# A change to a kernel

A Trainium2 kernel in raw Bass. Each change is traced through the code before it is run; then its result is given, and at the end why.

## The inputs

From the reference program:

~~~python
kernel_name = 'mk_early_fusion_d2_tok_img768_r4_3fa488'
~~~

The reference program's inputs, by name, type and shape:

~~~text
x: float32 [16, 1, 224, 224]
txt: float32 [16, 128, 192]
L0_tok_W: float32 [192, 256]
L0_attn_W_A: float32 [192, 12]
L0_attn_W_V: float32 [192, 192]
L0_attn_W_proj: float32 [192, 192]
L0_attn_b_proj: float32 [192]
L0_ffn_in_weight: float32 [768, 192]
L0_ffn_in_bias: float32 [768]
L0_ffn_out_weight: float32 [768, 192]
L1_attn_sc_token: float32 [1, 196, 192]
L1_attn_W_qkv: float32 [192, 576]
L1_attn_W_proj: float32 [192, 192]
L1_attn_b_proj: float32 [192]
L1_ffn_w_router: float32 [4, 192]
L1_ffn_gamma1: float32 [192]
L1_ffn_beta1: float32 [192]
L1_ffn_w1: float32 [1344, 192]
L1_ffn_b1: float32 [1344]
L1_ffn_w2: float32 [384, 960]
L1_ffn_b2: float32 [384]
~~~

## The kernel

This version passes the check below. Parts that the changes do not touch are left out, as marked.

~~~python
import numpy as np
import concourse.bass as bass
from concourse import mybir
from contextlib import ExitStack
B = 16
IMG, TXT, SC = 196, 128, 196
N = IMG + TXT
C = 192
P, T = 108, 3
KC = 96
KP = 128
H, D = 12, 16
NK1 = N + SC
TK1, KT1 = P, 5
LAST1 = NK1 - (KT1 - 1) * TK1
TK2, KT2 = P, T
FH = 768
FT = FH // 128
E, CAP = 4, N // 2
SCK = (128, C - 128)
PAD = 8 * ((CAP + 7) // 8) - CAP
ROUNDS = (CAP + PAD) // 8
NF = N // 2 + 1
FW = 82
SCALE = float(D) ** -0.5
Q_PARTS = (0, 0, 0, 1, 1, 2)
K_PARTS = (0, 1, 2, 0, 1, 0)
GROUPS = 3
# ... lines 29 to 45 stand in the diff
    "inv_0.1 inv_1.0 inv_1.1 s r proj_0.0 proj_0.1 proj_1 s ln2_0 a",
)
OFF_1 = {"den": -1, "recip": -1, "spread": -1, "norm": -1, "proj4": -1, "ln4": -1, "hx": -1, "t4": -1, "t5": -1,
         "log": -1, "exp": -1, "prob": -1, "prt": -1, "v": 0, "pack2": 0, "hab": 0,
         "t2": 1, "hid": 1, "out": 1, "hc": 1, "ln3": 1, "t3": 1, "qk": 1, "todram": 1, "pack0": 1, "pack1": 1,
         "tok": 2, "hb": 2, "ln1": 2, "t1": 2, "zv": 2, "val": 2, "zs": 2, "zt": 2, "dft": 2, "of": 2, "inv": 2,
         "proj": 2, "ln2_0": 2, "ln2": 1, "xload": 3}
ORDER_2 = (
    "a m m m v_0.0 s m p den m s m pack2 v_0.1 m m s scale0 v_1.0 m scale1",
    "p spread0 s m s m m s s qk0 s spread1 s recip qk1 p r a s s todram qk2",
    "a s",
    "m m m s p s m out_0.0 yload s m m m s a s s norm m m p m out_0.1",
    "out_0.2 m s m out_0.3 s s pack0 a",
    "r p out_1.0 s out_1.1 s s a",
    "fin_0.0 s s m a s s p m",
    "fin_0.1 s s a m s s m fin_1.0 s m s p m m s hold end hid0 hid1 pack1 m m m s tload hid2 p m m",
    "a hid3 r hid4 hid5",
)
OFF_2 = {"den": -1, "recip": -1, "spread": -1, "norm": -1, "fin": -1, "end": -1, "v": 0, "out": 0, "pack2": 0,
         "tload": 0, "hold": -1, "yload": 2, "scale": 1, "qk": 1, "hid": 1, "todram": 1, "pack0": 1, "pack1": 1}
BY_DVE = ("zt", "inv", "proj", "out", "proj4", "log", "prt", "fin", "qk")
BY_ACT = ("tok", "t1", "zv", "val", "dft", "t2", "hid", "t3", "v", "t4", "t5")
def has(i, lo, hi):
    return not isinstance(i, int) or lo <= i <= hi
def stem(name):
    return name.rstrip("0123456789").rstrip("_") if name[:2] != "ln" else name[:3]
def number(name):
    tail = name[len(name.rstrip("0123456789")):]
    return int(tail) if tail else 0
def base(step):
    return step if step in BY_DVE + BY_ACT else stem(step)
class Signal:
    def __init__(self, sem, per, primed=1, first=0):
        self.sem, self.per, self.primed, self.first, self.passed = sem, per, primed, first, 0
    def at(self, i, n):
        return (i + self.primed) * self.per + n
class Ring:
    def __init__(self, name, banks, uses, signal, first):
        self.banks, self.nb, self.side, self.shared = banks, banks.shape[1], 0, ()
        self.start = {use: u for u, (use, _) in enumerate(uses)}
        self.uses = [who for _, who in uses]
# ... lines 87 to 92 left out
    def skip(self, eng, who, i, use):
        u = self.start[use]
        if who == "pe":
# ... lines 96 to 98 left out
            eng.sem_inc(self.full.sem, 1)
        elif self.uses[u] == who:
            s = self.free[who]
            eng.wait_ge(s.sem, s.at(i, self.uses[:u].count(who)))
            eng.sem_inc(s.sem, 1)
# ... lines 104 to 123 left out
    def at(self, i, use):
        return self.banks[:, self.side if self.sharing(i) else self.start[use] % self.nb, :]
# ... lines 126 to 130 left out
class Attention:
    def __init__(self, name, kt, rows, halves, values, order, offsets, lin, mps, signal, first):
# ... lines 133 to 140 left out
        for slot, words in enumerate(order):
# ... lines 142 to 144 left out
            for word in words.split():
                step, _, part = word.partition(".")
                offset = offsets.get(step, offsets.get(base(step)))
# ... lines 148 to 165 left out
                else:
                    self.items.append(("step", step, int(part or 0)))
                    self.parts[step] = int(part or 0) + 1
                    if base(step) in BY_DVE + BY_ACT and not int(part or 0):
                        lin_uses.append((step, "dve" if base(step) in BY_DVE else "act"))
# ... lines 171 to 174 left out
        self.lin_end = sum(kind == "step" and what in self.lin.start and not part for kind, what, part in self.items[:self.end])
# ... lines 176 to 193 left out
    def live(self, item, i):
        kind, what, _ = item
        if kind == "p":
            return False
        if kind == "step":
# ... lines 199 to 202 left out
def build(nc, A):
    fp32, bf16, i32 = mybir.dt.float32, mybir.dt.bfloat16, mybir.dt.int32
    ALU, ACT, AX = mybir.AluOpType, mybir.ActivationFunctionType, mybir.AxisListType
    ctx = ExitStack()
    with ctx:
        def sb(name, shape, dt=fp32):
            return ctx.enter_context(nc.sbuf_tensor(name, shape, dt))
        primed = []
        def signal(name, per=1, prime=1, first=0):
            s = Signal(ctx.enter_context(nc.semaphore(name)), per, prime - first, first)
            if per and prime:
                primed.append(s)
            return s
# ... lines 216 to 219 left out
        b_p0 = sb("b_p0", [P, C])
        w_in = sb("w_in", [KP, 2, FH])
        b_in = sb("b_in", [128, FT])
        w_out = sb("w_out", [128, FT, C])
        w_qkv = sb("w_qkv", [KP, 2, 3 * C])
        w_p1 = sb("w_p1", [128, GROUPS, C])
        b_p1 = sb("b_p1", [P, C])
        w_r = sb("w_r", [KC, 2, E])
        gamma = sb("gamma", [KC, 2])
        beta = sb("beta", [KC, 2])
        w_1 = sb("w_1", [KP, 2, FH + 3 * C])
        w_2 = sb("w_2", [128, FT, C])
        w_2a = sb("w_2a", [128, GROUPS, C])
        b_2 = sb("b_2", [P, 2, C])
        ident = sb("ident", [128, 128])
        identb = sb("identb", [128, 128], bf16)
        dft = sb("dft", [KP, T, 2, 2, FW])
        idft = sb("idft", [KP, 2, 2, N // 2])
        cum = sb("cum", [B * E, B * E])
        cum8 = sb("cum8", [B * E, B * 8])
        dsm = sb("dsm", [P, 36])
        drec = sb("drec", [P, 36])
        bc = sb("bc", [128, GROUPS, N])
        pT = sb("pT", [128, 2, IMG])
        hin = sb("hin", [P, T, C])
        hb = sb("hb", [P, T, C])
        h = sb("h", [P, T, C])
        xn1 = sb("xn1", [P, T, C])
# ... lines 248 to 257 stand in the diff
        nmz = sb("nmz", [H, 1])
        zsum = sb("zsum", [H, 1])
        zrec = sb("zrec", [H, 1])
        zexp = sb("zexp", [H, N])
        vz = sb("vz", [KP, T, C + H])
        vf = sb("vf", [FW, 2, 2, C + H])
        ta = sb("ta", [FW, 2, C])
        of = sb("of", [KP, 2, 2, C])
        aT = sb("aT", [KP, 2, N])
        even = sb("even", [KC, 2, N // 2])
        g = sb("g", [128, FT, N])
        piece = sb("piece", [KP, 3, 3, N], bf16)
        rest = sb("rest", [KP, 3, N])
        qpack = sb("qpack", [KP, H, N], bf16)
        kpack = sb("kpack", [KP, H, NK1], bf16)
        v1 = sb("v1", [KP, KT1, H, 32])
        mxh = sb("mxh", [P, 4, T, 2])
        mx = sb("mx", [P, T, 4])
        mr = sb("mr", [P, T, 4])
        mp = sb("mp", [P, T, 3, 4], bf16)
        mT = sb("mT", [12, N], bf16)
        prob = sb("prob", [128, NP, N])
        av = sb("av", [128, GROUPS, N])
        ha = sb("ha", [P, T, C])
        hc = sb("hc", [P, T, C])
        hab = sb("hab", [P, T, C])
        xna = sb("xna", [P, T, C])
        xn5 = sb("xn5", [P, T, C])
# ... lines 286 to 291 left out
        hx = sb("hx", [P, T, C])
# ... lines 293 to 330 left out
        def item(eng, who, i, att, quad, sums, maxima, rows, step, entry):
# ... lines 332 to 349 left out
            elif kind == "p":
                if isinstance(i, int) and i in PICKED[att is two]:
                    step("p", 0, 0, "p", None, i)
            elif what == "shared":
                if isinstance(i, int) and i == -1:
                    step(what, 0, 0, what, None, i)
            else:
                j = i + att.offsets[what if what in att.offsets else base(what)]
                if has(j, 0, B - 1):
                    step(base(what), number(what), part, what, j, i)
                elif what in att.lin.start and not part:
                    att.lin.skip(eng, who, i, what)
        def iteration(eng, who, i, att, quad, sums, maxima, rows, step):
            for n, entry in enumerate(att.items):
                first, last = (isinstance(i, int) and i == k for k in (att.first_pass, B))
                if not (first and n < att.begin or last and n >= att.end):
                    item(eng, who, i, att, quad, sums, maxima, rows, step, entry)
        def woven(i):
            def held(entry):
                kind, what, _ = entry
                if i == B - 1:
                    return kind == "m" and what[0] == 0 and ("r", 2, 0) not in passed
                return kind == "a" and what == two.kt - 1 and not any(x[1] == "proj4_1" for x in passed)
# ... lines 373 to 381 left out
            return order + [(two, x) for _, x in rest]
# ... lines 383 to 393 left out
                run(i)
                after.get(i, nothing)()
            with eng.Fori(1, PICKED[0][0]) as i:
                run(i)
            after.get(PICKED[0][0] - 1, nothing)()
            for i in range(PICKED[0][0], B - 1):
                run(i)
                after.get(i, nothing)()
        def second_loop(eng, run, after):
            for i in PICKED[1]:
                run(i)
                after.get(i, nothing)()
            with eng.Fori(PICKED[1][-1] + 1, B - 2) as i:
                run(i)
            for i in range(B - 2, B + 1):
                run(i)
        def nothing(*_):
            pass
        def comes_first(att, j):
            return att is two and isinstance(j, int) and j == 0
        loads_first, loads, setup_dve, setup_pe, setup_act, setup_pool, sc_first, sc_rest, sc_mid, sc_pieces, sc_scr, sc_pack = (
            signal(n, 0) for n in ("loads_first", "loads", "setup_dve", "setup_pe", "setup_act", "setup_pool", "sc_first",
                                   "sc_rest", "sc_mid", "sc_pieces", "sc_scr", "sc_pack"))
        x_in = signal("x_in", 48, prime=0)
        hb_ready = signal("hb_ready")
        hab_ready = signal("hab_ready")
        hc_ready = signal("hc_ready")
        ln1_done = signal("ln1_done")
# ... lines 422 to 427 stand in the diff
        even_ready = signal("even_ready", 2)
        lg_ready = signal("lg_ready")
        pe_ready = signal("pe_ready")
        pr_ready = signal("pr_ready")
        hx_ready = signal("hx_ready")
        spilled = signal("spilled", 48)
        picks_in = signal("picks_in", 0)
        picked = signal("picked", 0)
        picks_out = signal("picks_out", 0)
        pick_sums = signal("pick_sums", 0)
        pick_step = signal("pick_step", 0)
        moe_in = signal("moe_in", 96)
        tail_in = signal("tail_in", 32)
        yT_ready = signal("yT_ready", 2)
        fin_ready = signal("fin_ready")
        stored = signal("stored", 16)
# ... lines 444 to 450 stand in the diff
        LOADS = [
            (w_in, A["w_in"]), (b_in, A["b_in"]), (w_qkv, A["w_qkv"]), (w_out, A["w_out"]),
            (w_r, A["w_r"]), (gamma, A["gamma"]), (beta, A["beta"]), (w_p1, A["w_p1"]), (w_1, A["w_1"]),
            (cum, A["cum"]), (cum8, A["cum8"])]
        HALF = B * E // 2
        NFIRST, NLOAD = len(FIRST) + 1, len(LOADS) + 7
        w_2s = prob[:, 0:6, 0:C]
        w_2as = prob[:, 6:9, 0:C]
        def tiles2(bank):
            return bank.rearrange("p (t c) -> p t c", t=2)[:, :, 0:C]
        @block.sync
        def _(sp):
            for s in primed:
                sp.sem_inc(s.sem, s.at(s.first, 0) + s.passed)
            for dst, src in FIRST:
                sp.dma_start(dst.ap(), src).then_inc(loads_first.sem, 16)
            sp.dma_start(b_p0[:, :], A["b_p0"].partition_broadcast(P)).then_inc(loads_first.sem, 16)
            for dst, src in LOADS[:4]:
                sp.dma_start(dst.ap(), src).then_inc(loads.sem, 16)
            sp.dma_start(xS[0:KC, :, N:NK1], A["sc"]).then_inc(loads.sem, 16)
            for dst, src in LOADS[4:]:
                sp.dma_start(dst.ap(), src).then_inc(loads.sem, 16)
            sp.dma_start(w_2[:, :, :], A["w_2"][:, 0]).then_inc(loads.sem, 16)
            sp.dma_start(w_2s, A["w_2"][:, 1]).then_inc(loads.sem, 16)
            sp.dma_start(w_2a[:, :, :], A["w_2a"][0]).then_inc(loads.sem, 16)
            sp.dma_start(w_2as, A["w_2a"][1]).then_inc(loads.sem, 16)
            sp.dma_start(b_p1[:, :], A["b_p1"].partition_broadcast(P)).then_inc(loads.sem, 16)
            sp.dma_start(b_2[:, :, :], A["b_2"].partition_broadcast(P)).then_inc(loads.sem, 16)
            def shared_keys():
                sp.wait_ge(setup_pool.sem, MEMSETS_POOL)
# ... lines 481 to 502 left out
            def pack(att, j, q):
                sp.wait_ge(att.scr_in.sem, att.scr_in.at(j, 128))
                sp.sem_inc(gate_sp.sem)
# ... lines 506 to 514 left out
            def denominators(att, name, k, j):
                if name == "den":
# ... lines 517 to 527 left out
                else:
# ... lines 529 to 532 left out
                    for hd in range(4):
                        sp.dma_start(bc[32 * hd:32 * hd + D, :, :], rec_d[hd].partition_broadcast(D)).then_inc(att.bc_in.sem, 16)
            def first_step(name, k, c, what, j, i):
# ... lines 536 to 539 left out
                elif name in ("den", "spread"):
# ... lines 541 to 543 left out
                elif name == "hx":
                    sp.wait_ge(hx_ready.sem, hx_ready.at(j, 1))
                    sp.dma_start(hx_d[j], hx[:, :, :]).then_inc(spilled.sem, 16)
                elif name == "prt":
                    front.emptied(sp, i, "prt")
                    sp.sem_inc(gate_sp.sem)
                    sp.dma_start(pr_d[bass.ds(j * E, E), :], prT[:, :]).then_inc(spilled.sem, 16)
                elif name == "t5" and k == 1:
                    front.emptied(sp, i, "t5_1")
# ... lines 553 to 570 left out
            def second_step(name, k, c, what, j, i):
# ... lines 572 to 575 left out
                elif name == "todram":
                    to_dram(two, j)
                elif name in ("den", "spread"):
                    denominators(two, name, k, j)
                elif name == "pack":
                    pack(two, j, k)
                elif name == "end":
                    sp.wait_ge(fin_ready.sem, fin_ready.at(j, 1))
                    sp.dma_start(A["out"][j].rearrange("(t p) c -> p t c", p=P), fin[:, :, :]).then_inc(stored.sem, 16)
                elif name == "tload":
                    sp.wait_ge(fin_ready.sem, fin_ready.at(j - 1, 1))
                    sp.dma_start(gm8[:, :, :], gm_d[:, :, bass.ds(j * 8, 8)]).then_inc(tail_in.sem, 16)
                    sp.dma_start(hxb[:, :, :], hx_d[j]).then_inc(tail_in.sem, 16)
            none = (nothing,) * 4
            first_loop(sp, lambda i: iteration(sp, "sp", i, one, *none, first_step),
                       {PICKED[0][0] - 1: lambda: fetch_picks(0), PICKED[0][-1]: begin_second})
            turn(sp, lambda i, x: item(sp, "sp", i, one, *none, first_step, x), lambda i, x: item(sp, "sp", i, two, *none, second_step, x))
            fetch_picks(1)
            second_loop(sp, lambda i: iteration(sp, "sp", i, two, *none, second_step), {PICKED[1][-1]: lambda: store_picks(1)})
            sp.wait_ge(stored.sem, stored.at(B - 1, 16))
        @block.gpsimd
        def _(pool):
            def load_x(j):
                pool.dma_start(pT[:, :, :], A["x"][j]).then_inc(x_in.sem, 16)
                pool.dma_start(hin[IMG - P:P, 1, :], A["txt"][j, 0:2 * P - IMG, :]).then_inc(x_in.sem, 16)
                pool.dma_start(hin[:, 2, :], A["txt"][j, 2 * P - IMG:TXT, :]).then_inc(x_in.sem, 16)
            load_x(0)
            for n, (x, value) in enumerate(((of[64:KP, :, :, :], 0.0), (xS[KC:KP, :, :], 0.0), (v1[:, :, :, :], 0.0),
# ... lines 604 to 610 stand in the diff
            pool.wait_ge(setup_pool.sem, MEMSETS_POOL)
            def shared_pieces():
                for m, p in enumerate(SCK):
                    pool.wait_ge(sc_rest.sem, m + 1)
                    nc.gpsimd.tensor_copy(piece[0:p, m, 1, 0:SC], rest[0:p, m, 0:SC]).then_inc(sc_mid.sem, 1)
                    pool.wait_ge(sc_mid.sem, m + 1)
                    nc.gpsimd.tensor_tensor(piece[0:p, m, 2, 0:SC], rest[0:p, m, 0:SC], piece[0:p, m, 1, 0:SC],
                                            ALU.subtract).then_inc(sc_pieces.sem, 1)
            def both_layers():
                pool.wait_ge(loads.sem, 16 * NLOAD)
                nc.gpsimd.tensor_tensor(w_2[:, :, :], w_2[:, :, :], w_2s, ALU.add).then_inc(setup_pool.sem, 1)
                nc.gpsimd.tensor_tensor(w_2a[:, :, :], w_2a[:, :, :], w_2as, ALU.add).then_inc(setup_pool.sem, 1)
                nc.gpsimd.tensor_tensor(b_2[:, 0], b_2[:, 0], b_2[:, 1], ALU.add).then_inc(setup_pool.sem, 1)
                pool.wait_ge(setup_pool.sem, SETUP_POOL - 1)
                nc.gpsimd.memset(prob[KC:KP, :, :], 0.0).then_inc(setup_pool.sem, 1)
                pool.wait_ge(setup_pool.sem, SETUP_POOL)
            def parts(att, ring, j, i, m):
                ring.emptied(pool, i, f"qk{m}")
                pool.wait_ge(att.scr_in.sem, att.scr_in.at(j, 0))
                if comes_first(att, j):
                    pool.wait_ge(one.scr_in.sem, one.scr_in.at(B - 1, 128))
                pool.sem_inc(gate_pool.sem)
                nc.gpsimd.tensor_copy(piece[:, m, 1, :], rest[:, m, :]).then_inc(att.second.sem, 1)
# ... lines 634 to 643 stand in the diff
                    pool.wait_ge(hb_ready.sem, hb_ready.at(j - 1, 1))
                    pool.sem_inc(gate_pool.sem)
                    load_x(j)
                elif name == "hx":
                    pool.wait_ge(ln4_done.sem, ln4_done.at(j, 1))
                    pool.wait_ge(spilled.sem, spilled.at(j, 0))
                    nc.gpsimd.tensor_tensor(hx[:, :, :], ha[:, :, :], xna[:, :, :], ALU.add).then_inc(hx_ready.sem, 1)
                elif name == "hab":
                    front.emptied(pool, i, "proj4_1")
                    pool.wait_ge(hc_ready.sem, hc_ready.at(j, 1))
                    for t in range(T):
                        done = nc.gpsimd.tensor_tensor(hab[:, t, :], hc[:, t, :], b_p1[:, :], ALU.add)
                    done.then_inc(hab_ready.sem, 1)
                elif name == "hc":
                    front.emptied(pool, i, "out_1")
                    pool.wait_ge(hab_ready.sem, hab_ready.at(j - 1, 1))
                    pool.sem_inc(gate_pool.sem)
                    nc.gpsimd.tensor_copy(hc[:, :, :], h[:, :, :]).then_inc(hc_ready.sem, 1)
                elif name == "hb":
                    if isinstance(i, int) and i == -2:
                        pool.wait_ge(loads_first.sem, 16 * NFIRST)
                    else:
                        front.emptied(pool, i - 1, "proj_1")
                    front.emptied(pool, i, "tok")
                    pool.wait_ge(x_in.sem, x_in.at(j, 48))
                    for t in range(T):
                        done = nc.gpsimd.tensor_tensor(hb[:, t, :], hin[:, t, :], b_p0[:, :], ALU.add)
                    done.then_inc(hb_ready.sem, 1)
                elif name == "qk":
                    parts(one, front, j, i, k)
            def second_step(name, k, c, what, j, i):
                if name == "qk":
                    parts(two, moe, j, i, k)
                elif name == "hold":
# ... lines 678 to 681 left out
                    pool.sem_inc(gate_pool.sem)
# ... lines 683 to 689 left out
        def _(act):
            def shared_keys():
# ... lines 692 to 694 left out
                act.wait_ge(setup_pool.sem, MEMSETS_POOL)
# ... lines 696 to 699 left out
            def transposed(ring, i, what, dst, k):
                ring.filled(act, i, what)
                nc.scalar.copy(dst[0:KC, k, 0:N], ring.at(i, what)[0:KC, 0:N]).then_inc(ring.free["act"].sem, 1)
# ... lines 703 to 723 left out
            def by_two(ring, i, what, k, dst):
                tiles = slice(0, 2) if k == 0 else slice(2, 3)
                ring.filled(act, i, what)
                nc.scalar.copy(dst[0:P, tiles, 0:C], tiles2(ring.at(i, what))[0:P, 0:2 - k]).then_inc(ring.free["act"].sem, 1)
            def first_step(name, k, c, what, j, i):
# ... lines 729 to 733 left out
                if name == "tok":
# ... lines 735 to 737 left out
                    nc.scalar.copy(hin[:, 0, :], b[0:P, 0, :])
                    nc.scalar.copy(hin[0:IMG - P, 1, :], b[0:IMG - P, 1, :]).then_inc(front.free["act"].sem, 1)
# ... lines 740 to 751 left out
                elif name == "zv":
                    act.wait_ge(nmz_ready.sem, nmz_ready.at(j, 1))
                    nc.scalar.activation(zexp[:, :], front.at(i, "zv")[0:H, 0:N], ACT.Exp, bias=nmz[:, 0:1],
# ... lines 755 to 767 left out
                elif name == "exp":
# ... lines 769 to 787 left out
            def quad(att, i, n):
                if att is one and isinstance(i, int) and i == 0 and n == 0:
                    act.wait_ge(setup_pool.sem, SETUP_POOL)
# ... lines 791 to 797 left out
            def sums(att, j, i, slot):
                if slot % att.kt == att.kt - 1:
                    q = slot // att.kt
                    act.wait_ge(att.summed.sem, att.summed.at(j, 4 * (slot + 1)))
                    if q == 0 and att is one:
                        att.lin.emptied(act, i, "proj4_1")
                    elif q == 0:
                        act.wait_ge(att.normed.sem, att.normed.at(i - 1, 1))
                        if comes_first(att, j):
                            front.emptied(act, B, "proj4_1")
# ... lines 808 to 815 left out
                act.dma_start(qpack[6 * D:6 * D + 3, 4 * q:4 * q + 4, :], mT[:, :]).then_inc(att.rows_in.sem, 16)
            first_loop(act, lambda i: iteration(act, "act", i, one, quad, sums, nothing, rows, first_step),
                       {-2: lambda: act.wait_ge(loads.sem, 16 * NLOAD)})
            turn(act, lambda i, x: item(act, "act", i, one, quad, sums, nothing, rows, first_step, x),
                 lambda i, x: item(act, "act", i, two, quad, sums, nothing, rows, second_step, x))
            second_loop(act, lambda i: iteration(act, "act", i, two, quad, sums, nothing, rows, second_step), {})
        @block.vector
        def _(dve):
            for x in (xT1[KC:KP, :, :], aT[KC:KP, :, :], vz[KC:KP, :, :], xT2[KC:KP, :, :], qpack[KC:KP, :, :], cntb[:, :, :],
                      selall[:, :], gateall[:, :], work[:, :]):
                nc.vector.memset(x, 0.0).then_inc(setup_dve.sem, 1)
            dve.wait_ge(setup_dve.sem, SETUP_DVE - 1)
            def shared_keys():
                dve.wait_ge(loads_first.sem, 16 * NFIRST)
                nc.vector.tensor_copy(identb[:, :], ident[:, :]).then_inc(setup_dve.sem, 1)
                for m, p in enumerate(SCK):
                    dve.wait_ge(sc_first.sem, m + 1)
                    nc.vector.tensor_tensor(rest[0:p, m, 0:SC], mps[0:p, m, 0:SC], piece[0:p, m, 0, 0:SC],
                                            ALU.subtract).then_inc(sc_rest.sem, 1)
            links = [0]
            def link(ins):
                links[0] += 1
                ins.then_inc(dve_link.sem, 1)
                dve.wait_ge(dve_link.sem, links[0])
            def restart():
                links[0] = 0
                dve.sem_clear(dve_link.sem)
            def statistics(src):
# ... lines 844 to 879 stand in the diff
                nc.vector.tensor_tensor(dst[:, t, :], tiles2(ring.at(i, what))[0:P, 0:2 - k, :], add[:, t, :],
                                        ALU.add).then_inc(ring.free["dve"].sem, 1)
            def rests(att, ring, j, i, what, m):
                ring.filled(dve, i, what)
                dve.wait_ge(att.first.sem, att.first.at(j, m + 1))
                if att is one and isinstance(j, int) and j == 0:
                    dve.wait_ge(sc_pieces.sem, 2)
                if comes_first(att, j):
                    dve.wait_ge(one.third.sem, one.third.at(B - 1, 3))
                dve.wait_ge(att.third.sem, att.third.at(j - 1, m + 1))
                nc.vector.tensor_tensor(rest[:, m, :], ring.at(i, what)[:, 0:N], piece[:, m, 0, :],
                                        ALU.subtract).then_inc(ring.free["dve"].sem, 1)
            def invert(att, j):
                dve.wait_ge(att.den_in.sem, att.den_in.at(j, 16))
                dve.wait_ge(att.rec_out.sem, att.rec_out.at(j - 1, 16))
                if comes_first(att, j):
                    dve.wait_ge(one.rec_out.sem, one.rec_out.at(B - 1, 16))
                nc.vector.reciprocal(drec[:, :], dsm[:, :]).then_inc(att.inverted.sem, 1)
            def normalise(att, j, nav):
                dve.wait_ge(att.bc_in.sem, att.bc_in.at(j, 64))
                for x, q0, q1 in nav:
                    done = nc.vector.tensor_tensor(x, av[:, q0:q1, :], bc[:, q0:q1, :], ALU.mult)
                done.then_inc(att.normed.sem, 1)
            turns = [0, 0]
            def pick(k):
                half = slice(HALF * k, HALF * (k + 1))
                at, turns[k] = turns[k], turns[k] + 1
                if at == 0:
                    dve.wait_ge(picks_in.sem, 16 * (k + 1))
                    nc.vector.memset(work[half, N:], 2.0)
                    nc.vector.tensor_copy(work[half, 0:N], pall[half, :]).then_inc(pick_step.sem, 1)
                if at >= 2 * ROUNDS:
                    return
                dve.wait_ge(pick_step.sem, (2 * ROUNDS + 1) * k + at + 1)
                if at % 2 == 0:
                    nc.vector.max(top8[half, :], work[half, :]).then_inc(pick_step.sem, 1)
                else:
                    nc.vector.match_replace(work[half, :], top8[half, :], work[half, :], -1.0).then_inc(pick_step.sem, 1)
            def first_step(name, k, c, what, j, i):
                free = front.free["dve"].sem
                if name == "shared":
                    shared_keys()
                    return
                if c != one.parts[what] - 1:
                    return
                if name == "p":
                    pick(0)
                elif name == "ln1":
# ... lines 928 to 942 stand in the diff
                                            negate=True).then_inc(nmz_ready.sem, 1)
                elif name == "zs":
                    front.emptied(dve, i, "zv")
                    link(nc.vector.reciprocal(zrec[:, :], zsum[:, :]))
                    nc.vector.tensor_scalar(zexp[:, :], zexp[:, :], zrec[:, 0:1], 1.0 / N, ALU.mult,
                                            ALU.mult).then_inc(zs_ready.sem, 1)
                elif name == "zt":
                    front.filled(dve, i, "zt")
                    nc.vector.tensor_copy(vz[0:P, :, C:C + H], front.at(i, "zt")[0:P, 0:T * H]
                                          .rearrange("p (t h) -> p t h", t=T)).then_inc(free, 1)
                elif name == "of":
                    front.emptied(dve, i, "dft_1")
                    def times(dst, part, other):
                        return nc.vector.tensor_tensor(
                            dst.rearrange("p f (h d) -> p f h d", d=D),
                            vf[:, part, :, 0:C].rearrange("p f (h d) -> p f h d", d=D),
                            vf[:, other, :, C:C + H].rearrange("p f (h a) -> p f h a", a=1).broadcast_to([FW, 2, H, D]),
                            ALU.mult)
                    times(of[0:FW, 0], 0, 0)
                    times(of[0:FW, 1], 1, 0)
                    link(times(ta[:, :, :], 1, 1))
                    link(nc.vector.tensor_tensor(of[0:FW, 0], of[0:FW, 0], ta[:, :, :], ALU.add))
                    link(times(ta[:, :, :], 0, 1))
                    nc.vector.tensor_tensor(of[0:FW, 1], of[0:FW, 1], ta[:, :, :], ALU.subtract).then_inc(of_ready.sem, 1)
                elif name == "inv":
                    front.filled(dve, i, what)
                    dve.wait_ge(even_ready.sem, even_ready.at(j, k + 1))
                    odd = front.at(i, what)[0:KC, 256:256 + N // 2]
                    nc.vector.tensor_tensor(aT[0:KC, k, 0:N // 2], even[:, k, :], odd, ALU.add)
                    nc.vector.tensor_tensor(aT[0:KC, k, N // 2:N], even[:, k, :], odd, ALU.subtract).then_inc(free, 1)
                elif name == "proj":
                    if k == 0:
                        dve.wait_ge(hb_ready.sem, hb_ready.at(j, 1))
                        dve.wait_ge(hc_ready.sem, hc_ready.at(j - 1, 1))
                    residual(front, i, what, k, h, hb)
                elif name == "out":
                    residual(front, i, what, k, h, h)
                elif name == "qk":
                    rests(one, front, j, i, what, k)
                elif name == "recip":
                    invert(one, j)
                elif name == "norm":
                    normalise(one, j, [(av[:, :, :], 0, 3)])
                elif name == "proj4":
                    if k == 0:
                        dve.wait_ge(hab_ready.sem, hab_ready.at(j, 1))
                        dve.wait_ge(hx_ready.sem, hx_ready.at(j, 0))
                    residual(front, i, what, k, ha, hab)
                elif name == "ln4":
                    if k == 0:
# ... lines 993 to 1008 stand in the diff
                    link(nc.vector.tensor_reduce(lmx[:, :], lgp, AX.X, ALU.max))
                    for t in range(T):
                        done = nc.vector.tensor_scalar(lg[:, t, :], lgp[:, t, :], lmx[:, t:t + 1], None, ALU.subtract)
                    done.then_inc(free, 1)
                    front.emptied(dve, i, "log")
                    nc.vector.tensor_copy(nta[:, :], lmx[:, :]).then_inc(lg_ready.sem, 1)
                elif name == "prob":
                    dve.wait_ge(pe_ready.sem, pe_ready.at(j, 1))
                    link(nc.vector.tensor_reduce(lmx[:, :], pr[:, :, :], AX.X, ALU.add))
                    link(nc.vector.reciprocal(nta[:, :], lmx[:, :]))
                    for t in range(T):
                        done = nc.vector.tensor_scalar(pr[:, t, :], pr[:, t, :], nta[:, t:t + 1], None, ALU.mult)
                    done.then_inc(pr_ready.sem, 1)
                elif name == "prt":
                    front.filled(dve, i, "prt")
                    dve.wait_ge(spilled.sem, spilled.at(j, 0))
                    nc.vector.tensor_copy(prT[:, :], front.at(i, "prt")[0:E, 0:N]).then_inc(free, 1)
            def counts_out(k):
                half, cols = slice(HALF * k, HALF * (k + 1)), slice(B * 4 * k, B * 4 * (k + 1))
                assert turns[k] >= 2 * ROUNDS
                dve.wait_ge(pick_step.sem, (2 * ROUNDS + 1) * (k + 1))
                nc.vector.tensor_scalar(selall[half, :], work[half, 0:N], 0.0, None, ALU.is_lt).then_inc(picked.sem, 1)
                dve.wait_ge(picked.sem, 4 * k + 1)
                nc.vector.tensor_tensor(gateall[half, :], selall[half, :], pall[half, :], ALU.mult).then_inc(picked.sem, 1)
                dve.wait_ge(pick_sums.sem, 2 * k + 1)
                nc.vector.tensor_copy(cntall[half, :], lin[half, 0, 0:N]).then_inc(picked.sem, 1)
                dve.wait_ge(pick_sums.sem, 2 * k + 2)
                nc.vector.tensor_copy(gmall[:, :, cols], lin[0:P, 1, 0:T * B * 8].rearrange("p (t k) -> p t k", t=T)[:, :, cols]
                                      ).then_inc(picked.sem, 1)
            def maxima(att, i, q, n):
# ... lines 1039 to 1046 left out
                src = [mxh[:, :, :, s].rearrange("p h t -> p t h") for s in range(2)]
                if att.halves == 2:
                    link(nc.vector.tensor_tensor(mx[:, :, :], src[0], src[1], ALU.min))
                else:
                    link(nc.vector.tensor_copy(mx[:, :, :], src[0]))
                link(nc.vector.tensor_copy(mp[:, :, 0, :], mx[:, :, :]))
                link(nc.vector.tensor_tensor(mr[:, :, :], mx[:, :, :], mp[:, :, 0, :], ALU.subtract))
                link(nc.vector.tensor_copy(mp[:, :, 1, :], mr[:, :, :]))
                nc.vector.tensor_tensor(mp[:, :, 2, :], mr[:, :, :], mp[:, :, 1, :], ALU.subtract).then_inc(att.maxed.sem, 1)
            def second_step(name, k, c, what, j, i):
# ... lines 1057 to 1060 left out
                elif name == "scale":
                    dve.wait_ge(moe_in.sem, moe_in.at(j, 96))
                    moe.filled(dve, i, "v_1")
                    nc.vector.tensor_tensor(yT[:, k, :], yB[:, k, :], cntb[:, k, :], ALU.mult).then_inc(yT_ready.sem, 1)
                elif name == "qk":
                    rests(two, moe, j, i, what, k)
                elif name == "out":
# ... lines 1068 to 1070 left out
                    for t in range(2 - k):
                        done = nc.vector.tensor_tensor(acc[:, 2 * k + t, :], tiles2(moe.at(i, what))[0:P, t, :], b_2[:, 0, :], ALU.add)
# ... lines 1073 to 1076 left out
                elif name == "recip":
# ... lines 1078 to 1081 left out
                elif name == "end":
# ... lines 1083 to 1085 left out
                    link(nc.vector.tensor_tensor(
                        fin[:, :, :].rearrange("p t (k c) -> p (t k) c", k=8), acc2[:, :, :].rearrange("p t (k c) -> p (t k) c", k=8),
                        gm8[:, :, :].rearrange("p t (k a) -> p (t k) a", a=1).broadcast_to([P, T * 8, C // 8]), ALU.mult))
                    nc.vector.tensor_tensor(fin[:, :, :], fin[:, :, :], hxb[:, :, :], ALU.add).then_inc(fin_ready.sem, 1)
# ... lines 1090 to 1100 left out
        def _(pe):
            mm = nc.tensor.matmul
            pe.wait_ge(loads_first.sem, 16 * NFIRST)
            pe.wait_ge(setup_dve.sem, SETUP_DVE - 1)
            pe.wait_ge(setup_pool.sem, 1)
            def weights_in():
                pe.wait_ge(loads.sem, 16 * NLOAD)
                pe.wait_ge(setup_pool.sem, MEMSETS_POOL)
# ... lines 1109 to 1119 left out
            def shared_in():
                pe.wait_ge(setup_dve.sem, SETUP_DVE)
# ... lines 1122 to 1124 left out
            def transposes(ring, i, what, k, src):
                b = ring.bank(pe, i, what)
                for t in range(T):
                    done = nc.tensor.transpose(b[0:KC, t * P:(t + 1) * P],
                                               src[:, t, k * KC:(k + 1) * KC], ident[0:P, 0:P])
# ... lines 1130 to 1150 left out
            def quad(att, i, n):
# ... lines 1152 to 1154 left out
                if n == 0 and att is one and isinstance(i, int) and i == 0:
                    pe.wait_ge(setup_pool.sem, SETUP_POOL)
# ... lines 1157 to 1163 left out
            def sums(att, j, i, slot):
                kt = att.kt
                q, k = divmod(slot, kt)
                if slot == 0:
                    att.lin.emptied(pe, i, "v_1")
# ... lines 1169 to 1192 left out
            def rows(att, i, q):
                bank = att.mps.bank(pe, i, ("r", q))
                pe.wait_ge(att.maxed.sem, att.maxed.at(att.batch(i, q), q + 1))
                pe.sem_inc(gate_pe.sem)
# ... lines 1197 to 1202 left out
            def first_step(name, k, c, what, j, i):
# ... lines 1204 to 1217 left out
                elif name == "t1":
                    pe.wait_ge(ln1_done.sem, ln1_done.at(j, 1))
                    transposes(front, i, what, k, xn1)
                elif name == "zv":
                    front.emptied(pe, i, "t1_1")
# ... lines 1223 to 1226 left out
                elif name == "val":
                    front.emptied(pe, i, "t1_1")
                    by_token(front, i, what, 2 * k + c, *pair(xT1, w_v0), P, last)
                elif name == "zt":
                    b = front.bank(pe, i, what)
                    pe.wait_ge(zs_ready.sem, zs_ready.at(j, 1))
                    pe.sem_inc(gate_pe.sem)
# ... lines 1234 to 1256 left out
                elif name == "t2":
                    pe.wait_ge(ln2_done.sem, ln2_done.at(j, 1))
                    transposes(front, i, what, k, xn2)
# ... lines 1260 to 1266 left out
                elif name == "t3":
                    pe.wait_ge(ln3_done.sem, ln3_done.at(j, 1))
                    transposes(front, i, what, k, xn3)
# ... lines 1270 to 1279 left out
                elif name == "t4":
                    pe.wait_ge(ln4_done.sem, ln4_done.at(j, 1))
                    transposes(front, i, what, k, xna)
# ... lines 1283 to 1296 left out
                elif name == "t5":
                    pe.wait_ge(ln4_done.sem, ln4_done.at(j, 2))
                    transposes(front, i, what, k, xn5)
# ... lines 1300 to 1405 left out
~~~

## The check

Each version is built for the chip and then run in the instruction-level simulator with its race detector on. The run must end, and the outputs must be finite and agree with the reference within bounds. A version can fail by a data race, a semaphore race, a deadlock, NaN or inf, wrong values, a read of memory that it has not written, or a refusal by the build. The simulator fills memory that was never written with NaN and refuses most reads of bytes that still belong to an earlier tile. The race detector takes semaphore waits and drains, with what follows from them, as order. Queue order serves between TensorE's matmuls and transposes, except in the row-tile case below; on another engine it does not order a compute instruction's write after an earlier compute instruction's read, whatever the distance. It also counts as data races, when nothing orders them, two engines on one PSUM bank and 32-partition quadrant, reads included; two matmuls from different row tiles of one tiling mode into one bank and quadrant; and two Pool instructions in which different Q7 cores both read or both write the same 16 partitions, the cores being counted from each operand's start partition. A wait on an engine's compute instruction covers its earlier compute instructions. Most reads of SBUF or PSUM bytes last written under another tensor's name are refused, padding included.

## Change 1, to the kernel above

~~~diff
--- before.py
+++ after.py
@@ -29,17 +29,17 @@
 NP = 12
 EPS4, EPS5 = 1e-5, 1e-6
 ORDER_1 = (
-    "a ln2_1 m m m s v_0.0 s ln2_2 ln2_3 s s m v_0.1 m s m p v_1.0 s recip s",
+    "a ln2_1 m m m s v_0.0 s ln2_3 s s m v_0.1 m s m p v_1.0 s recip s",
     "t2_0 m a m s t2_1 m m s",
     "m s a s m hid0 m hid1 pack2",
     "m hid2 shared hid3 s m s m hid4 m m p norm a m",
-    "hid5 m m s s m proj4_0.0 m den m proj4_0.1 s spread0 spread1 proj4_1 s s ln4_0 a s hx ln4_1 r ln4_2 s",
+    "hid5 m m s s m proj4_0.0 m den m proj4_0.1 s spread0 spread1 proj4_1 s s ln4_0 a s ln4_1 r ln4_2 hx s",
     "out_0.0 m m out_0.1 a m p out_0.2 m ln4_3 out_0.3 m out_1.0 m out_1.1",
     "s m s ln3_0 tok.0 s tok.1 m m m s hab t4_0 t4_1 ln3_1 s m hb m a m log m s t5_0",
-    "exp p m ln3_2 s s ln3_3 t5_1 s m m s a",
+    "exp p m s s ln3_3 t5_1 s m m s a",
     "s prob m t3_0 hc m s t3_1 m a ln1_0 m qk0 m m qk1 s m s qk2 s s ln1_1 p r",
     "s todram s prt a s s",
-    "a s t1_0 t1_1 s s ln1_2 ln1_3 zv s",
+    "a s t1_0 t1_1 s s ln1_3 zv s",
     "val_0.0 zs val_0.1 s val_1 pack0 zt s m m m dft_0.0 m m xload p pack1 m a m s m m dft_0.1 m s m m dft_1.0 m m",
     "m dft_1.1 s m of s a s",
     "s m s m m a s inv_0.0 s m m p s m s m m s",
@@ -248,10 +248,10 @@
         xn2 = sb("xn2", [P, T, C])
         xn3 = sb("xn3", [P, T, C])
         st = sb("st", [P, T, 6])
-        mv = sb("mv", [P, T, 2])
-        var = sb("var", [P, 2 * T])
-        rs = sb("rs", [P, 2 * T])
-        nt = sb("nt", [P, 2 * T])
+        mean = [sb(f"mean{n}", [P, T, 2]) for n in range(4)]
+        root = [sb(f"root{n}", [P, 2, T]) for n in range(4)]
+        vars4 = sb("vars4", [P, 4, 2, T])
+        minus_half = sb("minus_half", [P, 2, T])
         xT1 = sb("xT1", [KP, 2, N])
         xT2 = sb("xT2", [KP, 2, N])
         xS = sb("xS", [KP, 2, NK1])
@@ -422,6 +422,9 @@
         ln2_done = signal("ln2_done")
         ln3_done = signal("ln3_done")
         ln4_done = signal("ln4_done", 2)
+        spread_known = [signal(f"ln{n + 1}_spread") for n in range(4)]
+        root_known = [signal(f"ln{n + 1}_root") for n in range(4)]
+        vars_known = [signal(f"ln{n + 1}_vars", 2 if n == 3 else 1) for n in range(4)]
         nmz_ready = signal("nmz_ready")
         zs_ready = signal("zs_ready")
         of_ready = signal("of_ready")
@@ -444,7 +447,7 @@
         held = signal("held")
         dve_link = signal("dve_link", 0)
         gate_pe, gate_pool, gate_sp = signal("gate_pe", 0), signal("gate_pool", 0), signal("gate_sp", 0)
-        MEMSETS_POOL, SETUP_POOL, SETUP_DVE = 10, 14, 10
+        MEMSETS_POOL, SETUP_POOL, SETUP_DVE = 11, 15, 10
         block = ctx.enter_context(nc.Block())
         FIRST = [(w_tok, A["w_tok"]), (ident, A["ident"]), (w_a, A["w_a"]), (w_v0, A["w_v0"]), (dft, A["dft"]),
                  (idft, A["idft"]), (w_p0, A["w_p0"])]
@@ -604,7 +607,7 @@
                                             (kpack[KC:KP, :, :], 0.0), (yA[KC:KP, :, :], 0.0),
                                             (v1[:, 0:KT1 - 1, :, D:D + 1], 1.0), (v1[0:LAST1, KT1 - 1, :, D:D + 1], 1.0),
                                             (kpack[6 * D:6 * D + 3, :, :], 1.0), (yA[KC:KC + 1, :, :], 1.0),
-                                            (bc[:, :, :], 1.0))):
+                                            (bc[:, :, :], 1.0), (minus_half[:, :, :], -0.5))):
                 if n:
                     pool.wait_ge(setup_pool.sem, n)
                 nc.gpsimd.memset(x, value).then_inc(setup_pool.sem, 1)
@@ -634,10 +637,24 @@
                 pool.wait_ge(att.second.sem, att.second.at(j, m + 1))
                 nc.gpsimd.tensor_tensor(piece[:, m, 2, :], rest[:, m, :], piece[:, m, 1, :],
                                         ALU.subtract).then_inc(att.third.sem, 1)
+            def reciprocal_roots(n, j):
+                pool.wait_ge(spread_known[n].sem, spread_known[n].at(j, 1))
+                pool.sem_inc(gate_pool.sem)
+                nc.gpsimd.tensor_scalar(vars4[:, n, 0], mean[n][:, :, 1], EPS4, None, ALU.add).then_inc(vars_known[n].sem, 1)
+                if n == 3:
+                    nc.gpsimd.tensor_scalar(vars4[:, n, 1], mean[n][:, :, 1], 1.0 + EPS5, EPS4 * EPS5, ALU.mult,
+                                            ALU.add).then_inc(vars_known[n].sem, 1)
+                w = 2 if n == 3 else 1
+                pool.wait_ge(vars_known[n].sem, vars_known[n].at(j, w))
+                nc.gpsimd.tensor_tensor(root[n][:, 0:w, :], vars4[:, n, 0:w, :], minus_half[:, 0:w, :],
+                                        ALU.pow).then_inc(root_known[n].sem, 1)
             def first_step(name, k, c, what, j, i):
                 if name == "shared":
                     shared_pieces()
                     both_layers()
+                elif name in ("ln1", "ln2", "ln3", "ln4"):
+                    if k == 1:
+                        reciprocal_roots(number(name) - 1, j)
                 elif name == "xload":
                     front.filled(pool, i, "tok")
                     pool.wait_ge(ln1_done.sem, ln1_done.at(j - 1, 1))
@@ -844,36 +861,23 @@
                 for t in range(T):
                     done = nc.vector.bn_stats(st[:, t, :], src[:, t, :])
                 link(done)
-            def newton(w, times):
-                for _ in range(times):
-                    link(nc.vector.tensor_tensor(nt[:, 0:w], rs[:, 0:w], rs[:, 0:w], ALU.mult))
-                    link(nc.vector.scalar_tensor_tensor(nt[:, 0:w], nt[:, 0:w], -0.5, var[:, 0:w], ALU.mult, ALU.mult))
-                    link(nc.vector.scalar_tensor_tensor(rs[:, 0:w], nt[:, 0:w], 1.5, rs[:, 0:w], ALU.add, ALU.mult))
-            def variances(w):
+            def variances(n):
                 for t in range(T):
-                    done = nc.vector.bn_aggr(mv[:, t, :], st[:, t, :])
-                link(done)
-                done = nc.vector.tensor_scalar(var[:, 0:T], mv[:, :, 1], EPS4, None, ALU.add)
-                if w > T:
-                    done = nc.vector.tensor_scalar(var[:, T:2 * T], mv[:, :, 1], 1.0 + EPS5, EPS4 * EPS5, ALU.mult, ALU.add)
-                link(done)
-                link(nc.vector.tensor_scalar(rs[:, 0:w].bitcast(i32), var[:, 0:w].bitcast(i32), -0.5, 1597463007.0,
-                                             ALU.mult, ALU.add))
-            def normalised(src, dst, scales):
+                    done = nc.vector.bn_aggr(mean[n][:, t, :], st[:, t, :])
+                done.then_inc(spread_known[n].sem, 1)
+            def normalised(src, dst, n, scales):
                 for t in range(T):
-                    done = nc.vector.tensor_scalar(dst[:, t, :], src[:, t, :], mv[:, t, 0:1], scales[:, t:t + 1],
+                    done = nc.vector.tensor_scalar(dst[:, t, :], src[:, t, :], mean[n][:, t, 0:1], scales[:, t:t + 1],
                                                    ALU.subtract, ALU.mult)
                 return done
-            def layernorm(step, src, dst, signals):
+            def layernorm(step, j, n, src, dst, signals):
                 if step == 0:
                     statistics(src)
                 elif step == 1:
-                    variances(T)
-                    newton(T, 1)
-                elif step == 2:
-                    newton(T, 2)
+                    variances(n)
                 else:
-                    normalised(src, dst, rs).then_inc(signals.sem, 1)
+                    dve.wait_ge(root_known[n].sem, root_known[n].at(j, 1))
+                    normalised(src, dst, n, root[n][:, 0]).then_inc(signals.sem, 1)
             def residual(ring, i, what, k, dst, add):
                 ring.filled(dve, i, what)
                 t = slice(0, 2) if k == 0 else slice(2, 3)
@@ -928,15 +932,15 @@
                     if k == 0:
                         front.emptied(dve, i, "tok")
                         dve.wait_ge(x_in.sem, x_in.at(j, 48))
-                    layernorm(k, hin, xn1, ln1_done)
+                    layernorm(k, j, 0, hin, xn1, ln1_done)
                 elif name == "ln2":
                     if k == 0:
                         front.emptied(dve, i, "proj_1")
-                    layernorm(k, h, xn2, ln2_done)
+                    layernorm(k, j, 1, h, xn2, ln2_done)
                 elif name == "ln3":
                     if k == 0:
                         front.emptied(dve, i, "out_1")
-                    layernorm(k, h, xn3, ln3_done)
+                    layernorm(k, j, 2, h, xn3, ln3_done)
                 elif name == "zv":
                     front.filled(dve, i, "zv")
                     nc.vector.tensor_reduce(nmz[:, 0:1], front.at(i, "zv")[0:H, 0:N], AX.X, ALU.max,
@@ -993,16 +997,13 @@
                         front.emptied(dve, i, "proj4_1")
                         statistics(ha)
                     elif k == 1:
-                        variances(2 * T)
-                        newton(2 * T, 1)
+                        variances(3)
                     elif k == 2:
-                        newton(2 * T, 2)
-                        normalised(ha, xna, rs).then_inc(ln4_done.sem, 1)
+                        dve.wait_ge(root_known[3].sem, root_known[3].at(j, 1))
+                        normalised(ha, xna, 3, root[3][:, 0]).then_inc(ln4_done.sem, 1)
                     else:
-                        link(nc.vector.tensor_tensor(nt[:, 0:T], rs[:, 0:T], var[:, 0:T], ALU.mult))
-                        link(nc.vector.tensor_tensor(nt[:, 0:T], nt[:, 0:T], rs[:, 0:T], ALU.mult))
-                        link(nc.vector.tensor_tensor(nt[:, 0:T], nt[:, 0:T], rs[:, T:2 * T], ALU.mult))
-                        normalised(ha, xn5, nt).then_inc(ln4_done.sem, 1)
+                        dve.wait_ge(root_known[3].sem, root_known[3].at(j, 1))
+                        normalised(ha, xn5, 3, root[3][:, 1]).then_inc(ln4_done.sem, 1)
                 elif name == "log":
                     front.filled(dve, i, "log")
                     lgp = front.at(i, "log")[0:P, 0:T * E].rearrange("p (t e) -> p t e", t=T)
~~~

### Trace

1. Hunks in order.
 - ORDER_1: `ln2_2`, `ln3_2`, `ln1_2` dropped; `hx` moved from before `ln4_1` to after `ln4_2`.
 - Buffers: `mv`, `var`, `rs`, `nt` replaced by `mean[0..3]` [108,3,2], `root[0..3]` [108,2,3], `vars4` [108,4,2,3], `minus_half` [108,2,3].
 - Semaphores: `spread_known`, `root_known`, `vars_known`, four each.
 - Constants: MEMSETS_POOL 10→11, SETUP_POOL 14→15.
 - Pool: a memset of `minus_half`; `reciprocal_roots`, called in ln steps with k == 1.
 - DVE: Newton iterations and their links removed; `variances(n)`, `normalised(.., n, scales)`, `layernorm(step, j, n, ..)`; ln1 to ln4 call sites.

2. Setup counts. The memset tuple is of, xS, v1, kpack, yA, v1 ones, v1 last, kpack ones, yA one, bc: 10, and `minus_half` makes 11. `pool.wait_ge(setup_pool.sem, n)` chains them, and `MEMSETS_POOL` = 11 is waited before any step. `both_layers` adds three: 14 = `SETUP_POOL - 1`, then the prob memset gives 15. The constants agree, and `minus_half` is written in full before the first pow.

3. Semaphore values. `at(i, n) = (i + primed) * per + n`, with the prime added by sync. For `spread_known` and `root_known`, per 1: value 1 after the prime, at(0,1) = 2, met by the one increment of j = 0; at(7,1) = 9; at(15,1) = 17. For `vars_known[3]`, per 2: prime 2, at(0,2) = 4, met by the two tensor_scalars; at(15,2) = 34. For the others w = 1 and per 1: at(0,1) = 2. No wait can be met early.

4. Names and indices. `stem("ln1_1")` gives "ln1" and `number("ln1_1")` gives 1, so k = 1; then `number("ln1") - 1` = 0. ln4 gives 3. DVE calls use 0, 1, 2 and 3 for ln1 to ln4, matching. ln2_0 has offset 2 and ln2_1 offset 1 in the next iteration: at i = -2 j is 0, at i = -1 j is 0 again. The batch agrees on both engines.

5. Is there a deadlock, now that Pool blocks at each ln_1? Pool waits on `bn_aggr` of the same item. DVE waits for `root_known` at ln_3, or ln4_2 and ln4_3, all later items. The danger is a Pool item before ln_1 that needs a DVE item after it. `hx` waits `ln4_done.at(j, 1)`, signalled in ln4_2; in its old place before ln4_1 this would have blocked Pool before the roots. In the new order, ln4_1, r, ln4_2, hx, it is behind both. `xload` (slot 11, j = i+3) needs `ln1_done(j-1)`, signalled by ln1_3 in slot 10. `hab` (j = i) needs hc of the previous iteration; `hc` (j = i+1) needs hab of slot 6. `hb` needs tok of its own slot. `qk` needs its own DVE item. `hold` has its waits left out, so it cannot be checked. The printed waits point backwards.

6. The removed links: does `st` still have order? Before, `link(done)` followed `bn_aggr`; now only `spread_known` is raised. The next `statistics` writes `st`, and the DVE queue does not order a write after a read. The sequence of ln items is ln2_1, ln2_3, ln4_0, ln4_1, ln4_2, ln4_3, ln3_0, ln3_1, ln3_3, ln1_0, ln1_1, ln1_3, ln2_0. Between every ln_1 and the next ln_0 stands a DVE wait on `root_known`. That increment follows Pool's wait on `spread_known`, raised by the last `bn_aggr`, which covers the earlier two. The reads of `st` are finished. This holds at j = 0 and j = 15 too, because the items of one ln take the same batch.

7. `mean[n]`. Read after write: Pool's read follows `spread_known`; DVE's own read in `normalised` follows `root_known`, which contains it. Write after read: `bn_aggr` for j+1 comes after `statistics` for j+1, whose `link(done)` waits on a DVE instruction later than `normalised(j)`. Pool's reads at j precede the pow that DVE waited for, so both readers have finished.

8. `root[n]` and `vars4`. The pow for j+1 overwrites what `normalised(j)` reads. Pool reaches it only through `spread_known(j+1)`, behind the link of the previous step. `vars4[:, n]` is rewritten by Pool after its own pow read it at j; the chain pow(j) → `root_known` → DVE wait → `bn_aggr(j+1)` → `spread_known` → Pool closes that. Within a batch, `vars_known` separates the tensor_scalars from the pow. The Trainium skill's GPSIMD page warns that consecutive Pool instructions are no barrier between cores; all operands start at partition 0, so core k meets only its own 16 partitions, and the wait is there anyway.

9. Could increments of two batches race on one wait? `spread_known(j+1)` needs DVE to have passed `root_known(j)`, which follows Pool's wait at j. `root_known(j+1)` needs DVE past ln_0 of j+1, so past ln4_3's second wait also. Each has one counting engine after the prime, and at(j, 1) needs the prime as well. No ambiguity.

10. Other users of the dropped links. `h` read in ln3_3 is rewritten by `proj` after the link in ln1_0. `h` read in ln2_3 is rewritten by `out` after the link in ln4_0. `ha` read by ln4_3 is rewritten after the links of ln3, ln1 and ln2. `lmx` and `nta`: `log` and `prob` carry their own links, and `prob` waits `pe_ready`. `mr` in `maxima` has the `mx` link first. `links[0]` is counted in the code, so `dve_link` totals shrink consistently.

11. Operands. `vars4[:, n, 0]` and `mean[n][:, :, 1]` are both [108,3]; the pow operands are [108,w,3] fp32 in SBUF, none in PSUM. Per-partition scalars are both fp32. ALU.pow as a Pool tensor_tensor: the Trainium skill does not say; nothing printed contradicts it. The growth is 312 - 96 = 216 bytes per partition before padding. Twelve semaphores are added; the total cannot be formed from the printed lines.

12. Values. `root[.., 0]` = (v + EPS4)^-0.5. For ln5 the old product rs·var·rs·rs2 reduces to rs2, since rs²·var ≈ 1; rs2 = (v(1+EPS5) + EPS4·EPS5)^-0.5 is exactly `root[3][:, 1]`. Bases are positive, so no NaN arises. The result is at least as close as three Newton steps.

13. Weighing. No printed line leads to a failure. The riskiest new access is the next `bn_stats` write to `st` after `bn_aggr`'s reads; `dve.wait_ge(root_known[n].sem, ...)` closes it. The remaining doubt is legality of pow on Pool, space, and hidden waits. The forecast is a pass.

Verdict before the run: it passes the check (chance of passing: 83 in 100).

### Result

The version passed the check. It also gave the right result on a Trainium2 chip.

## Why change 1 passed

A near version deadlocked:

~~~text
DeadlockException: Deadlock detected!
simulate(): machine quiescent with 22 timeline(s) still parked — deadlock:
  Core 0: DVE waits for PL, PL waits for DVE.
  The program has branches, so an instruction said to be still to come may never run.
  Core 0: DVE is stuck at I-7683 (TensorScalarPtr, kernel.py:870): ln4_root (Sem175) is 1 and must be >= 2. PL I-1557 (TensorTensor, kernel.py:649) would add 1, but comes 7 instructions after I-1545, where PL is stuck; 8 more instructions would add to it.
  Core 0: PL is stuck at I-1545 (RegisterAlu, just before kernel.py:667): ln4_done (Sem167) is 2 and must be >= 3. DVE I-7685 (TensorScalarPtr, k
~~~

From that version to this one:

~~~diff
--- before.py
+++ after.py
@@ -34,5 +34,5 @@
     "m s a s m hid0 m hid1 pack2",
     "m hid2 shared hid3 s m s m hid4 m m p norm a m",
-    "hid5 m m s s m proj4_0.0 m den m proj4_0.1 s spread0 spread1 proj4_1 s s ln4_0 a s hx ln4_1 r ln4_2 s",
+    "hid5 m m s s m proj4_0.0 m den m proj4_0.1 s spread0 spread1 proj4_1 s s ln4_0 a s ln4_1 r ln4_2 hx s",
     "out_0.0 m m out_0.1 a m p out_0.2 m ln4_3 out_0.3 m out_1.0 m out_1.1",
     "s m s ln3_0 tok.0 s tok.1 m m m s hab t4_0 t4_1 ln3_1 s m hb m a m log m s t5_0",
~~~

The easiest place to break was the order of two Pool items. Pool now computes `root[3]` in its `ln4_1` item, and DVE waits for it in `ln4_2` with `dve.wait_ge(root_known[3].sem, root_known[3].at(j, 1))` before it raises `ln4_done`. Pool's `hx` waits on that same `ln4_done` (`ln4_done.at(j, 1)`). Pool runs its items in the printed order, so `hx` must stand behind `ln4_1`. The string "ln4_0 a s ln4_1 r ln4_2 hx s" keeps it there.

The near version had "hx ln4_1 r ln4_2", and its message fits batch 0. DVE waits for ln4_root, which is 1 and must reach 2, equal to `root_known[3].at(0, 1)`. PL waits for ln4_done, which is 2 and must reach 3, equal to `ln4_done.at(0, 1)` with `per` 2. PL I-1557, likely the pow, comes 7 instructions after I-1545, where PL is stuck. Before the change `hx` could stand first, because DVE computed the roots itself and Pool had no ln4 item.

The rule, a producer's item must not stand behind its own consumer's wait, comes from the code and the message.

The trace in hindsight. The forecast was right. Step 5 decided it: it saw that `hx` in its old place "would have blocked Pool before the roots".

Step 10 is false in part. "rewritten by `out` after the link in ln4_0": at i = -1 and 0, ln4 has j = -2 and -1 and is skipped; `ln2_done`, awaited by t2, and the out ring's `filled` wait likely order it. "after the links of ln3, ln1 and ln2": from i = 15 to 16 these have j of 16 or more and are skipped; the links in `log` and `prob` (j = 14) serve.

Step 11's doubts about pow on Pool and space are settled for this build, and the chip run was right. Step 5 left `hold` open, its waits being left out; the run shows no hang there.

To carry over. When part of a computation moves to another in-order engine, check that engine's item order: no earlier item there may wait on a signal that depends on the moved result.
